# A change to a kernel

A Trainium2 kernel in raw Bass. Each change is traced through the code before it is run; then its result is given, and at the end why.

## The inputs

The reference program's inputs, by name, type and shape:

~~~text
x: float32 [128, 64, 256]
adj: float32 [128, 64, 64]
L0_gnn_W: float32 [256, 256]
L0_gnn_a: float32 [512, 1]
L0_ffn_Wg: float32 [256, 8]
L0_ffn_bg: float32 [8]
L0_ffn_W1: float32 [8, 256, 512]
L0_ffn_W3: float32 [8, 256, 512]
L0_ffn_W2: float32 [8, 512, 256]
~~~

## The kernel

This version passes the check below. Parts that the changes do not touch are left out, as marked.

~~~python
from contextlib import ExitStack
import concourse.bass as bass
from concourse import mybir
F32 = mybir.dt.float32
F16 = mybir.dt.float16
I32 = mybir.dt.int32
ALU = mybir.AluOpType
ACT = mybir.ActivationFunctionType
AX_X = mybir.AxisListType.X
RMAX = bass.bass_isa.ReduceOp.max
P = 128
class Chain:
    def __init__(self, eng, sem, per_round):
        self.eng, self.sem, self.per_round, self.n = eng, sem, per_round, 0
    def begin(self, rnd):
        self.base, self.n = rnd * self.per_round, 0
    def tick(self, ins):
        ins.then_inc(self.sem, 1)
        self.n += 1
    def settle(self):
        self.eng.wait_ge(self.sem, self.base + self.n)
    def link(self, ins):
        self.tick(ins)
        self.settle()
    def end(self):
        assert self.n == self.per_round, (self.n, self.per_round)
def after(eng, semaphore, value):
    if not (isinstance(value, int) and value <= 0):
        eng.wait_ge(semaphore, value)
class Group:
    def __init__(self, q, k):
        self.q, k = (q + k // 4, k % 4) if k // 4 else (q, k)
        self.number, self.pair = 4 * self.q + k, 2 * self.q + k // 2
        self.slot4, self.slot2, self.pair_slot = k, k % 2, k // 2
        self.known = isinstance(self.q, int)
    def exists(self, n):
        return not self.known or 0 <= self.number < n
def gat_moe_kernel(nc, x, adj, gat_w, gat_a, wg, bg, w1, w3, w2, out):
    NB, S, D = x.shape
    NE, _, HID = w1.shape
    T = NB * S
    KD, KH = D // P, HID // P
    G = 4
    H = 2
    NH = G // H
    NG = T // (G * P)
    NPAIR = NG // 2
    assert S == 64 and D == 256 and NE == 8 and NPAIR == NE
    TOPK = 2
# ... lines 50 to 56 stand in the diff
    assert (NT - 3) % UNROLL == 0
    WM = KD * HID
    WE = 6 * WM
    assert KH * D == WM
# ... lines 61 to 65 left out
    OOB = float(4 * T)
    x_rows = x.rearrange("b s d -> (b s) d")
    out_rows = out.rearrange("b s d -> (b s) d")
    x_v = x_rows.rearrange("(g j p) d -> g p j d", j=G, p=P)
    out_v = out_rows.rearrange("(g j p) d -> g p j d", j=G, p=P)
    adj_v = adj.rearrange("(g b) s t -> g s b t", b=2 * G)
    w1_v = w1.rearrange("e (k p) n -> e p k n", p=P)
# ... lines 73 to 80 stand in the diff
        def bank(name):
            return ctx.enter_context(nc.psum_tensor(name, [P, 512], F32))
        def sem(name):
            return ctx.enter_context(nc.semaphore(name))
        def sems(name, n=2):
            return [sem(f"{name}{i}") for i in range(n)]
# ... lines 87 to 90 left out
        lower = sb("lower", [P, P], F16)
        ones16 = sb("ones16", [P, P], F16)
# ... lines 93 to 116 left out
        xs = [sb(f"xs{i}", [P, G, D]) for i in range(4)]
# ... lines 118 to 122 left out
        nm2 = [sb(f"nm2{i}", [P, G]) for i in range(2)]
# ... lines 124 to 126 left out
        ve2, rs2 = ([b[1 - i][:, G:2 * G] for i in range(2)] for b in (ve, rs))
        nmr2 = [sb(f"nmr2{i}", [P, G]) for i in range(2)]
        xT = [sb(f"xT{i}", [P, H, KD, P]) for i in range(NH)]
        whs = [sb(f"whs{i}", [P, G, D + 2]) for i in range(2)]
# ... lines 131 to 138 left out
        exh = [sb(f"exh{i}", [P, H, D]) for i in range(NH)]
        uu = [sb(f"uu{i}", [P, H, D]) for i in range(NH)]
        x1s = [sb(f"x1s{i}", [P, G, D]) for i in range(2)]
        wgatT = x1s[0][:, 0:KD, :]
        rows = [sb(f"rows{i}", [P, 2 * G, ROW]) for i in range(2)]
# ... lines 144 to 164 left out
        ones8 = sb("ones8", [P, NE])
        cum = sb("cum", [P, NE])
        ef = sb("ef", [P, NT])
        jt = sb("jt", [P, NT])
# ... lines 169 to 171 left out
        woff = sb("woff", [P, (NT + 1) // 4, UNROLL + 1], I32)
        trev = sb("trev", [P, NT])
        sc = sb("sc", [P, 3, NE])
        isc = sb("isc", [P, NE, 3], I32)
        ihb = sb("ihb", [P, NE], I32)
        tsc = sb("tsc", [P, 3, NT])
        tsel = wst[:, :, 0:NT]
        xr = [rows[1][:, 2 * i:2 * i + 2, :] for i in range(4)]
        xhi = [rows[0][:, i, 0:D].bitcast(F16).rearrange("p (k t) -> p k t", k=KD) for i in range(2)]
        xlo = [rows[0][:, 2 + i, 0:D].bitcast(F16).rearrange("p (k t) -> p k t", k=KD) for i in range(2)]
        sil = [xs[0][:, 2 * i:2 * i + 2, :].rearrange("p a b -> p (a b)") for i in range(2)]
# ... lines 183 to 194 stand in the diff
        metas = [sb(f"metas{i}", [P, 2, META]) for i in range(2)]
        yidx = [sb(f"yidx{i}", [P, 2], I32) for i in range(4)]
        banks = [bank(f"bank{i}") for i in range(8)]
        ps_t1, ps_t2, ps_e, ps_l = banks[0], banks[1], banks[2], banks[3]
        ps_wh, ps_h = banks[4:6], banks[6:8]
        ps_a, ps_b, ps_y = banks[0:2], banks[2:4], banks[4:6]
# ... lines 201 to 204 left out
        pool_set = sem("pool_set")
        dve_set = sem("dve_set")
# ... lines 207 to 210 left out
        x_loaded = sems("x_loaded", 4)
        adj_loaded = sems("adj_loaded")
# ... lines 213 to 223 left out
        rstd_ready = sem("rstd_ready")
# ... lines 225 to 236 left out
        att_done = sem("att_done")
        ex_ready = sem("ex_ready")
        u_ready = sem("u_ready")
        x1_ready = sem("x1_ready")
# ... lines 241 to 248 left out
        sel_ready = sem("sel_ready")
        rank_done = sem("rank_done")
        ps_l_read = sem("ps_l_read")
# ... lines 252 to 258 stand in the diff
        w_loaded = sem("w_loaded")
        wmax_ready = sem("wmax_ready")
        wmaxa_ready = sem("wmaxa_ready")
        wscale_ready = sem("wscale_ready")
        whi_ready = sem("whi_ready")
        wlo_ready = sem("wlo_ready")
        cnt_ready = sem("cnt_ready")
        pads_written = sem("pads_written")
# ... lines 267 to 273 stand in the diff
        slots_ready = sem("slots_ready")
        mchain = sem("mchain")
        meta_copied = sem("meta_copied")
        a_done = sems("a_done")
        sil_ready = sems("sil_ready")
        b_done = sems("b_done")
        h_ready = sems("h_ready")
        hhi_ready = sems("hhi_ready")
# ... lines 282 to 292 stand in the diff
        def run_steps(eng, step):
            for k in range(-2, 6):
                step(0, k)
            with eng.Fori(1, NG // 4 - 1) as q:
# ... lines 297 to 302 left out
        def _(sp):
            sp.dma_start(wgat[:], gat_w.rearrange("(k p) n -> p k n", p=P)).then_inc(small_loaded, 16)
# ... lines 305 to 307 left out
            sp.dma_start(wg_sb[:], wg.rearrange("(k p) n -> p k n", p=P)).then_inc(small_loaded, 16)
            sp.dma_start(bg_sb[:], bg.rearrange("(a e) -> a e", a=1)).then_inc(small_loaded, 16)
            def load_weights(e):
                for m, v in enumerate((w1_v, w3_v, w2_v)):
                    sp.dma_start(wst[:, m, :].rearrange("p (k n) -> p k n", k=v.shape[2]),
                                 v[bass.ds(e, 1)].rearrange("e p k n -> (e p) k n")).then_inc(w_loaded, 16)
            def load_x(g):
                after(sp, u_ready, NH * (g.number - 3))
                sp.dma_start(xs[g.slot4][:], x_v[bass.ds(g.number, 1)].rearrange("a p j d -> (a p) j d"))\
                    .then_inc(x_loaded[g.slot4], 16)
            def load_adj(g):
# ... lines 319 to 335 stand in the diff
                r = sp.value_load(cnti[0:1, e:e + 1], min_val=e * REGION, max_val=e * REGION + T)
                sp.dma_start(disp[bass.ds(r, TP), :].rearrange("(p a) n -> p a n", a=2), padrow[:]).then_inc(pads_written, 16)
            sp.wait_ge(pads_written, 16 * (NE + 1))
            for p in range(4):
                sp.wait_ge(scattered[p], 16 * TOPK * G * NPAIR // 2)
            sp.wait_ge(table_ready, 1)
            def load_rows(t, s, first=False):
# ... lines 343 to 350 stand in the diff
                load_rows(t, t, True)
            with sp.Fori(1, NT // 4) as i:
                for s in range(4):
# ... lines 354 to 374 stand in the diff
            n = [0]
            def put(ins):
                n[0] += 1
                ins.then_inc(pool_set, 1)
            put(v.memset(ident[:], 0.0))
            put(v.memset(eye64[:], 0.0))
            put(v.memset(lower[:], 1.0))
# ... lines 382 to 392 stand in the diff
            v.affine_select(out=eye64[:], in_=eye64[:], compare_op=ALU.not_equal, fill=1.0, base=0,
                            pattern=[[-1, S]], channel_multiplier=1).then_inc(consts_ready, 1)
            pool.wait_ge(consts_ready, 2)
            v.affine_select(out=eye64[:], in_=eye64[:], compare_op=ALU.not_equal, fill=1.0, base=-S,
                            pattern=[[-1, S]], channel_multiplier=1).then_inc(consts_ready, 1)
            v.affine_select(out=lower[:], in_=lower[:], compare_op=ALU.is_gt, fill=0.0, base=0,
                            pattern=[[1, P]], channel_multiplier=-1).then_inc(consts_ready, 1)
            pool.wait_ge(consts_ready, 4)
            def rstds(front, back):
                cols, par = slice(0 if front.exists(NG) else G, 2 * G if back.exists(NG) else G), front.slot2
# ... lines 403 to 407 left out
                if front.exists(NG) or back.exists(NG):
                    v.tensor_tensor(rs[par][:, cols], ve[par][:, cols], half[:, cols], ALU.pow)\
                        .then_inc(rstd_ready, 1)
                if back.exists(NG):
                    pool.wait_ge(rstd_ready, back.number + 4)
                    v.tensor_tensor(nmr2[back.slot2][:], nm2[back.slot2][:], rs2[back.slot2], ALU.mult)\
                        .then_inc(nmr2_ready, 1)
            def dispatch(g, p, j):
# ... lines 416 to 419 left out
                for k in range(TOPK):
                    v.indirect_dma_start(disp, bass.IndirectOffsetOnAxis(ap=idx[g.pair_slot][k][:, j:j + 1], axis=0),
                                         rows[g.pair_slot][:, j, :], None, bounds_check=PADROW - 1,
                                         oob_is_err=False).then_inc(scattered[2 * g.pair_slot + p], 16)
# ... lines 424 to 427 left out
            def step(q, k):
# ... lines 429 to 442 left out
                else:
# ... lines 444 to 446 left out
                        dispatch(last, 1, 3)
                    if new.exists(NG):
                        dispatch(new, 0, 0)
# ... lines 450 to 469 stand in the diff
            def norm2(g, j):
                if j == 0:
                    act.wait_ge(nmr2_ready, g.number + 1)
                    after(act, scattered[g.slot4], 16 * TOPK * G * g.q)
                v.activation(rows[g.pair_slot][:, g.slot2 * G + j, 0:D], x1s[g.slot2][:, j, :], ACT.Identity,
                             bias=nmr2[g.slot2][:, j:j + 1], scale=rs2[g.slot2][:, j:j + 1]).then_inc(xn2_ready, 1)
# ... lines 476 to 482 stand in the diff
                v.activation(xT[c][:], ps_t1[:].rearrange("p (h k t) -> p h k t", h=H, k=KD), ACT.Copy)\
                    .then_inc(xT_ready, 1)
            def projected(g, j):
                act.wait_ge(wh_done, G * g.number + j + 1)
                after(act, ps_e_read, g.number - 1)
                after(act, att_done, G * (g.number - 2) + j + 1)
                if j == 0:
                    act.wait_ge(rstd_ready, g.number + 1)
                v.activation(whs[g.slot2][:, j, :], ps_wh[j % 2][:, 0:D + 2], ACT.Copy,
                             scale=rs1[g.slot2][:, j:j + 1]).then_inc(whs_ready, 1)
# ... lines 493 to 497 left out
            def xn2_turned(g, c):
                act.wait_ge(t2_done, NH * g.number + c + 1)
# ... lines 500 to 502 left out
            def gate_exp(g):
                act.wait_ge(dlt_ready, g.pair + 1)
                v.activation(exd[:], dlt[:], ACT.Exp).then_inc(exd_ready, 1)
            def split_weights(e, m):
                act.wait_ge(wscale_ready, e + 1)
                v.activation(wall[:, bass.ds(e * WE + 2 * m * WM, WM)], wst[:, m, :], ACT.Copy,
                             scale=sbits[:, bass.ds(e, 1), m:m + 1].rearrange("p a b -> p (a b)").bitcast(F32))\
# ... lines 510 to 542 left out
            def x_high(t, s, first):
                act.wait_ge(xt_done, t + 1)
                if not first:
                    act.wait_ge(b_done[1], t - 1)
                v.activation(xhi[s], ps_xt[:].rearrange("p (k t) -> p k t", k=KD), ACT.Copy).then_inc(xhi_ready, 1)
            def silu(t, c, first):
                if not first:
                    act.wait_ge(h_ready[c], t)
                wait_apart(act, a_done[c], t + 1)
                v.activation(sil[c], ps_a[c][:], ACT.Silu, scale=tsc[:, 0, bass.ds(t, 1)]).then_inc(sil_ready[c], 1)
            def h_high(t, s, c, first):
                act.wait_ge(h_ready[c], t + 1)
                if not first:
# ... lines 556 to 569 stand in the diff
                if more:
                    x_high(t + 2, s, False)
                if not last:
                    silu(t + 1, 0, False)
# ... lines 574 to 587 stand in the diff
                for k in range(UNROLL):
# ... lines 589 to 603 stand in the diff
            v.memset(ones16[:], 1.0).then_inc(dve_set, 1)
            v.memset(ones1[:], 1.0).then_inc(dve_set, 1)
            v.memset(means[:], 1.0 / D).then_inc(dve_set, 1)
            for b in range(2):
# ... lines 608 to 613 stand in the diff
            dve.wait_ge(bg_done, 1)
            v.tensor_copy(bgb[:], banks[6][:, 0:NE].unsqueeze(1).to_broadcast([P, 2 * G, NE])).then_inc(bgb_ready, 1)
            dve.wait_ge(cm_done, 1)
            v.tensor_tensor(waug[:, :, 0:D], wgat[:], banks[7][:, 0:D].unsqueeze(1).to_broadcast([P, KD, D]),
                            ALU.subtract).then_inc(wc_ready, 1)
            for k in range(KD):
# ... lines 620 to 627 stand in the diff
                    c.settle()
                    if nm is not None:
                        c.tick(v.tensor_tensor(sm[:, 0, :], st[:, :, 1], st[:, :, 4], ALU.add))
                    c.tick(v.tensor_tensor(sm[:, 1, :], st[:, :, 1], st[:, :, 4], ALU.subtract))
                    c.tick(v.tensor_tensor(sm[:, 2, :], st[:, :, 2], st[:, :, 5], ALU.add))
                for c, st, sm, ve, scale, ready, nm in sets:
                    c.settle()
                    if nm is not None:
                        c.tick(v.tensor_scalar(nm[:], sm[:, 0, :], -0.5, None, ALU.mult))
                    c.tick(v.tensor_scalar(sm[:, 4, :], sm[:, 2, :], scale / D, EPS * scale, ALU.mult, ALU.add))
                    c.tick(v.scalar_tensor_tensor(out=sm[:, 3, :], in0=sm[:, 1, :], scalar=0.25 * scale,
                                                  in1=sm[:, 1, :], op0=ALU.mult, op1=ALU.mult))
                for c, st, sm, ve, scale, ready, nm in sets:
                    c.settle()
                    v.tensor_tensor(ve, sm[:, 3, :], sm[:, 4, :], ALU.add).then_inc(ready, 1)
# ... lines 643 to 646 left out
            def stats1(g, j):
                if j == 0:
                    c1.begin(g.number)
                    dve.wait_ge(x_loaded[g.slot4], 16 * (g.q + 1))
                c1.tick(v.bn_stats(st1[:, j, :], xs[g.slot4][:, j, :]))
            def stats2(g, j):
                if j == 0:
                    c2.begin(g.number)
                dve.wait_ge(x1_ready, NH * g.number + j // H + 1)
                c2.tick(v.bn_stats(st2[:, j, :], x1s[g.slot2][:, j, :]))
            def penalty(g):
                p = g.slot2
                dve.wait_ge(adj_loaded[p], 16 * (2 * g.q + g.pair_slot + 1))
# ... lines 660 to 679 left out
            def inverse(g):
                dve.wait_ge(aexp_ready, G * (g.number + 1))
                c3.tick(v.reciprocal(ainv[:], asum[:]))
            def attention(g):
                c3.settle()
                after(dve, att_done, G * (g.number - 1))
                for b in range(2):
                    h = slice(b * S, (b + 1) * S)
                    v.tensor_tensor(pblk[g.slot2][h, :, h], pex[h, :, :],
                                    ainv[h, :].unsqueeze(2).to_broadcast([S, G, S]), ALU.mult).then_inc(pblk_ready, 1)
                c3.end()
            def residual(g, c):
# ... lines 692 to 703 stand in the diff
                if front.exists(NG):
                    after(dve, rstd_ready, front.number - 1)
                    sets.append((c1, st1, sm1, ve1[front.slot2], 1.0, var1_ready, None))
                if back.exists(NG):
                    sets.append((c2, st2, sm2, ve2[back.slot2], 1.0 / (XS * XS), var2_ready, nm2[back.slot2]))
                variances(sets)
            cT = Chain(dve, chaint, 0)
            cT.begin(0)
            def inverse_scales():
                dve.wait_ge(hbits_ready, NE)
                cT.tick(v.tensor_scalar(isc[:], sbits[:], -1.0, 254.0 * 2 ** 23, ALU.mult, ALU.add))
                cT.link(v.tensor_scalar(ihb[:], hbits[:], -1.0, 254.0 * 2 ** 23, ALU.mult, ALU.add))
                iscf, hbf_, ihbf = isc[:].bitcast(F32), hbits[:].bitcast(F32), ihb[:].bitcast(F32)
                cT.tick(v.tensor_scalar(sc[:, 0, :], iscf[:, :, 0], 1.0 / XS, None, ALU.mult))
# ... lines 718 to 730 stand in the diff
                dve.wait_ge(lg_done, 2 * NH * (it + 1))
                logits = ps_l[:, 0:2 * G * NE].rearrange("p (j e) -> p j e", j=2 * G)
                v.scalar_tensor_tensor(out=lg[:], in0=logits, scalar=1.0 / XS, in1=bgb[:], op0=ALU.mult, op1=ALU.add)\
                    .then_inc(ps_l_read, 1)
                dve.wait_ge(ps_l_read, it + 1)
                c4.link(v.tensor_reduce(m1[:], lg[:], AX_X, ALU.max))
                c4.link(v.tensor_tensor(eq[:], lg[:], m1[:].unsqueeze(2).to_broadcast([P, 2 * G, NE]), ALU.is_equal))
                c4.link(v.tensor_tensor(hit[:], eq[:], rev[:], ALU.mult))
                meta = rows[g.pair_slot][:, :, D:ROW]
                c4.link(v.tensor_reduce(meta[:, :, 0], hit[:], AX_X, ALU.max))
                c4.link(v.tensor_tensor(oh[0][:], rev[:], meta[:, :, 0:1].to_broadcast([P, 2 * G, NE]), ALU.is_equal))
                c4.link(v.scalar_tensor_tensor(out=lg2[:], in0=oh[0][:], scalar=-3e38, in1=lg[:], op0=ALU.mult,
                                               op1=ALU.add))
                c4.link(v.tensor_reduce(m2[:], lg2[:], AX_X, ALU.max))
                v.tensor_tensor(dlt[:], m2[:], m1[:], ALU.subtract).then_inc(dlt_ready, 1)
                c4.link(v.tensor_tensor(eq[:], lg2[:], m2[:].unsqueeze(2).to_broadcast([P, 2 * G, NE]), ALU.is_equal))
                c4.link(v.tensor_tensor(hit[:], eq[:], rev[:], ALU.mult))
                c4.link(v.tensor_reduce(r2[:], hit[:], AX_X, ALU.max))
                c4.link(v.tensor_tensor(oh[1][:], rev[:], r2[:].unsqueeze(2).to_broadcast([P, 2 * G, NE]), ALU.is_equal))
                v.tensor_tensor(sel[:], oh[0][:], oh[1][:], ALU.add).then_inc(sel_ready, 1)
                c4.end()
# ... lines 752 to 758 stand in the diff
                c5.link(v.tensor_scalar(den[:], exd[:], 1.0, None, ALU.add))
                c5.link(v.reciprocal(meta[:, :, 1], den[:]))
                c5.tick(v.tensor_tensor(meta[:, :, 2], meta[:, :, 1], exd[:], ALU.mult))
                v.tensor_scalar(tok[:], tok[:], float(2 * G * P), None, ALU.add).then_inc(meta_ready, 1)
                dve.wait_ge(rank_done, it + 1)
                rank = ps_e[:, R0:R0 + 2 * G * NE].rearrange("p (j e) -> p j e", j=2 * G)
                c5.link(v.tensor_tensor(slot[:], rank, cnt[:].unsqueeze(1).to_broadcast([P, 2 * G, NE]), ALU.add))
                v.tensor_tensor(cnt[:], cnt[:], ps_e[:, R1:R1 + NE], ALU.add).then_inc(ranks_read, 1)
                for k in range(TOPK):
                    v.tensor_tensor(pick[k][:], slot[:], oh[k][:], ALU.mult).then_inc(picked, 1)
                dve.wait_ge(picked, TOPK * (it + 1))
                for p in range(2):
                    after(dve, scattered[2 * g.pair_slot + p], 16 * TOPK * G * g.q)
                for k in range(TOPK):
                    with nc.allow_low_precision("row numbers are whole and below 2^24"):
                        v.tensor_reduce(idx[g.pair_slot][k][:], pick[k][:], AX_X, ALU.add).then_inc(meta_ready, 1)
                c5.end()
            def weights_max(it):
                dve.wait_ge(w_loaded, 48 * (it + 1))
                if not (isinstance(it, int) and it == 0):
                    dve.wait_ge(wmaxa_ready, it)
                v.tensor_reduce(wmax[:], wst[:], AX_X, ALU.max, apply_absolute_value=True).then_inc(wmax_ready, 1)
            def weights_scale(it):
                cw.begin(it)
                dve.wait_ge(wmaxa_ready, it + 1)
# ... lines 784 to 787 left out
                v.tensor_scalar(sbits[:, bass.ds(it, 1), :].rearrange("p a b -> p (a b)"), ebf[:], -1.0,
                                268.0 * 2 ** 23, ALU.mult, ALU.add).then_inc(wscale_ready, 1)
# ... lines 790 to 793 left out
            def weights_low(it, m):
                dve.wait_ge(whi_ready, 3 * it + m + 1)
# ... lines 796 to 800 left out
            def step(q, k):
# ... lines 802 to 820 left out
                if not odd and Group(q, k - 2).exists(NG):
                    weights_low(Group(q, k - 2).pair, 2)
                if here.exists(NG):
                    inverse(here)
                if not odd and Group(q, k - 4).exists(NG):
                    place(Group(q, k - 4))
# ... lines 827 to 834 stand in the diff
                    penalty(front)
                if back.exists(NG):
# ... lines 837 to 842 left out
                if odd and Group(q, k - 3).exists(NG):
                    route(Group(q, k - 3))
# ... lines 845 to 858 left out
            cT.link(v.tensor_tensor_scan(cum[:], ones8[:], ntf[:], 0.0, ALU.mult, ALU.add))
            cT.tick(v.tensor_scalar(ef[:], tio[:], cum[:, 0:1], None, ALU.is_ge))
            cT.link(v.tensor_scalar(tmp[:, 0:NT], tio[:], cum[:, 0:1], ntf[:, 0:1], ALU.is_ge, ALU.mult))
            cT.link(v.tensor_tensor(jt[:], tio[:], tmp[:, 0:NT], ALU.subtract))
            for e in range(1, NE):
                cT.tick(v.scalar_tensor_tensor(out=ef[:], in0=tio[:], scalar=cum[:, e:e + 1], in1=ef[:],
                                               op0=ALU.is_ge, op1=ALU.add))
                cT.link(v.tensor_scalar(tmp[:, 0:NT], tio[:], cum[:, e:e + 1], ntf[:, e:e + 1], ALU.is_ge, ALU.mult))
                cT.link(v.tensor_tensor(jt[:], jt[:], tmp[:, 0:NT], ALU.subtract))
            cT.link(v.tensor_scalar(rowf[:], ef[:], float(REGION), None, ALU.mult))
# ... lines 869 to 874 stand in the diff
            quads = tmp[:].rearrange("p (i k) -> p i k", k=UNROLL)
            nq = (NT + 1) // UNROLL
            for k in range(UNROLL - 1):
                cT.tick(v.tensor_scalar(woff[:, :, k], quads[:, :, k], float(WE), None, ALU.mult))
            cT.tick(v.tensor_scalar(woff[:, 0:nq - 1, UNROLL - 1], quads[:, 0:nq - 1, UNROLL - 1], float(WE), None,
                                    ALU.mult))
            cT.link(v.tensor_scalar(woff[:, 0:nq - 1, UNROLL], quads[:, 1:nq, 0], float(WE), None, ALU.mult))
            v.tensor_scalar(ef[:], tmp[:, 0:NT], 0.0, None, ALU.add).then_inc(table_ready, 1)
            dve.wait_ge(table_ready, 1)
            for m in range(3):
                cT.tick(v.tensor_scalar(tsc[:, m, :], ef[:], 0.0, sc[:, m, 0:1], ALU.is_equal, ALU.mult))
            for e in range(1, NE):
                for m in range(3):
                    cT.tick(v.tensor_scalar(tsel[:, m, :], ef[:], float(e), sc[:, m, e:e + 1], ALU.is_equal, ALU.mult))
# ... lines 889 to 895 stand in the diff
                dve.wait_ge(xr_loaded[s4], 16 * (i + 1))
                v.tensor_copy(metas[s][:], xr[s4][:, :, D:ROW]).then_inc(meta_copied, 1)
            def x_low(t, s):
# ... lines 899 to 924 stand in the diff
                dve.wait_ge(b_done[c], t + 1)
                if not first:
                    dve.wait_ge(hlo_ready[c], t)
                v.scalar_tensor_tensor(out=hh[c], in0=ps_b[c][:], scalar=tsc[:, 1, bass.ds(t, 1)], in1=sil[c],
                                       op0=ALU.mult, op1=ALU.mult).then_inc(h_ready[c], 1)
            def h_low(t, s, c):
# ... lines 931 to 943 stand in the diff
                s = k % 2
# ... lines 945 to 955 stand in the diff
            x_low(0, 0)
            meta_copy(0, 0, 0, 0, True)
# ... lines 958 to 964 stand in the diff
            for k in range(UNROLL):
                step(k, 0, k, first=True)
            with dve.Fori(1, (NT - 3) // UNROLL) as i:
                for k in range(UNROLL):
# ... lines 969 to 989 stand in the diff
            last.then_inc(cm_done, 1)
            pe.wait_ge(wc_ready, 1)
# ... lines 992 to 996 left out
            for m in range(KD):
                for k in range(KD):
                    last = v.matmul(ps_wh[m][:, 0:2], wgatT[:, k, m * P:(m + 1) * P], avec[:, :, k],
# ... lines 1000 to 1006 stand in the diff
                if g.slot2 == 1:
                    after(pe, ranks_read, Group(g.q, g.slot4 - 5).pair + 1)
                pe.wait_ge(pen_ready, g.number + 1)
                for j in range(G):
                    last = v.matmul(ps_e[:, j * S:(j + 1) * S],
                                    adjs[p][:, 2 * j:2 * j + 2, :].rearrange("s b t -> s (b t)"), ident[0:S, 0:S],
                                    start=(j == 0), stop=False, skip_group_check=True)
                last.then_inc(pen_done, 1)
                pe.wait_ge(diag_ready, g.number + 1)
# ... lines 1016 to 1027 stand in the diff
                after(pe, xT_ready, NH * g.number + c)
                for h in range(H):
                    for k in range(KD):
                        last = v.transpose(ps_t1[:, (h * KD + k) * P:(h * KD + k + 1) * P],
                                           xs[g.slot4][:, H * c + h, k * P:(k + 1) * P], ident[:])
                last.then_inc(t1_done, 1)
            def project(g, j):
                pe.wait_ge(xT_ready, NH * g.number + j // H + 1)
                after(pe, whs_ready, G * g.number + j - 1)
# ... lines 1037 to 1040 left out
            def turn_xn2(g, c):
                pe.wait_ge(xn2_ready, G * g.number + H * (c + 1))
# ... lines 1043 to 1048 left out
            def logits(g, c):
                pe.wait_ge(xn2T_ready, NH * g.number + c + 1)
# ... lines 1051 to 1058 left out
            def ranks(g):
# ... lines 1060 to 1064 left out
                for i in range(1, n):
                    v.matmul(ps_e[:, R0 + i * NE:R0 + n * NE], ones16[:],
                             sel[:, 0:n - i, :].rearrange("p j e -> p (j e)"), start=False, stop=(i == n - 1),
                             skip_group_check=True)
# ... lines 1069 to 1101 left out
            pe.wait_ge(table_ready, 1)
            pe.wait_ge(wlo_ready, 3 * NE)
            def x_turn(t, s4, i, first):
                pe.wait_ge(xr_loaded[s4], 16 * (i + 1))
# ... lines 1106 to 1112 left out
            def product(s, w, base, c, bank, done):
                for h in range(2):
                    dst = bank[:, h * TP:(h + 1) * TP]
                    col = (2 * c + h) * P
# ... lines 1117 to 1122 left out
                last.then_inc(done, 1)
# ... lines 1124 to 1132 left out
            def down(t, s, w, first):
                pe.wait_ge(hlo_ready[0], t + 1)
                pe.wait_ge(hlo_ready[1], t + 1)
                if not first:
                    pe.wait_ge(yr_ready[0], t - 1)
                    pe.wait_ge(yr_ready[1], t - 1)
# ... lines 1139 to 1196 left out
~~~

## The check

Each version is built for the chip and then run in the instruction-level simulator with its race detector on. The run must end, and the outputs must be finite and agree with the reference within bounds. A version can fail by a data race, a semaphore race, a deadlock, NaN or inf, wrong values, a read of memory that it has not written, or a refusal by the build. The simulator fills memory that was never written with NaN and refuses most reads of bytes that still belong to an earlier tile.

## Change 1, to the kernel above

~~~diff
--- before.py
+++ after.py
@@ -50,7 +50,7 @@
     TP = 2 * P
     REGION = T + TP
     PADROW = NE * REGION
-    META = 6
+    META = 4
     ROW = D + META
     NT = TOPK * T // TP + NE - 1
     UNROLL = 4
@@ -73,8 +73,6 @@
     w3_v = w3.rearrange("e (k p) n -> e p k n", p=P)
     w2_v = w2.rearrange("e (k p) n -> e p k n", p=P)
     disp = nc.dram_tensor("disp", [PADROW + TP, ROW], F32).ap()
-    ybuf = nc.dram_tensor("ybuf", [TOPK * T, D], F32).ap()
-    y_v = ybuf.rearrange("(k g j p) d -> k g p j d", k=TOPK, j=G, p=P)
     with ExitStack() as ctx:
         def sb(name, shape, dt=F32):
             return ctx.enter_context(nc.sbuf_tensor(name, shape, dt))
@@ -183,12 +181,11 @@
         hh = [xs[1][:, 2 * i:2 * i + 2, :].rearrange("p a b -> p (a b)") for i in range(2)]
         hhi = [exh[i][:].rearrange("p a b -> p (a b)").bitcast(F16).rearrange("p (k t) -> p k t", k=KH) for i in range(2)]
         hlo = [uu[i][:].rearrange("p a b -> p (a b)").bitcast(F16).rearrange("p (k t) -> p k t", k=KH) for i in range(2)]
-        yr = [x1s[i // 2][:, 2 * (i % 2):2 * (i % 2) + 2, :] for i in range(4)]
-        xpart = [xs[2][:, 2 * i:2 * i + 2, :] for i in range(2)]
-        back_to_x = [sb(f"back_to_x{i}", [P, 2, 2]) for i in range(2)]
-        y0s = xs
-        y1s = [x1s[0][:], x1s[1][:], whs[0][:, :, 0:D], whs[1][:, :, 0:D]]
-        second = [sb(f"second{i}", [P, 2]) for i in range(2)]
+        yr = [xs[2][:, 2 * i:2 * i + 2, :] for i in range(2)]
+        xg = [xs[3][:, 2 * i:2 * i + 2, :] for i in range(2)]
+        minus16 = sb("minus16", [1, H * D], F16)
+        before = sb("before", [P, NT])
+        need = sb("need", [P, NT], I32)
         scale_probe = sb("scale_probe", [P, 1])
         gsel = [sb(f"gsel{i}", [P, 2, 2]) for i in range(2)]
         gate = [sb(f"gate{i}", [P, 2]) for i in range(2)]
@@ -252,7 +249,6 @@
         ranks_read = sem("ranks_read")
         chain5 = sem("chain5")
         meta_ready = sem("meta_ready")
-        way_ready = sem("way_ready")
         picked = sem("picked")
         hbits_ready = sem("hbits_ready")
         scattered = sems("scattered", 4)
@@ -267,7 +263,8 @@
         table_ready = sem("table_ready")
         scales_ready = sem("scales_ready")
         xr_loaded = sems("xr_loaded", 4)
-        xpart_ready = sems("xpart_ready")
+        x1_stored = sems("x1_stored")
+        xg_loaded = sems("xg_loaded")
         xt_done = sem("xt_done")
         xhi_ready = sem("xhi_ready")
         xlo_ready = sem("xlo_ready")
@@ -282,11 +279,7 @@
         hlo_ready = sems("hlo_ready")
         y_done = sem("y_done")
         yr_ready = sems("yr_ready")
-        y_stored = sems("y_stored", 4)
-        f_y0 = sems("f_y0", 4)
-        f_y1 = sems("f_y1", 4)
-        f_done = sem("f_done")
-        f_stored = sems("f_stored", 4)
+        y_stored = sems("y_stored")
         def wait_apart(eng, s, value):
             eng.wait_ge(s, value)
             eng.sem_inc(passed, 1)
@@ -319,17 +312,23 @@
                 after(sp, pen_done, g.number - 1)
                 sp.dma_start(adjs[g.slot2][:], adj_v[bass.ds(g.number, 1)].rearrange("a s b t -> (a s) b t"))\
                     .then_inc(adj_loaded[g.slot2], 16)
+            def store_x1(g):
+                sp.wait_ge(x1_ready, NH * (g.number + 1))
+                sp.dma_start(out_v[bass.ds(g.number, 1)].rearrange("a p j d -> (a p) j d"), x1s[g.slot2][:])\
+                    .then_inc(x1_stored[g.slot2], 16)
             def step(q, k):
                 here = Group(q, k)
                 if Group(q, k + 2).exists(NG):
                     load_x(Group(q, k + 2))
+                if Group(q, k - 2).exists(NG):
+                    store_x1(Group(q, k - 2))
                 if Group(q, k + 1).exists(NG):
                     load_adj(Group(q, k + 1))
                 if k % 2 == 0 and here.exists(NG):
                     after(sp, wlo_ready, 3 * here.pair)
                     load_weights(here.pair)
             run_steps(sp, step)
-            sp.wait_ge(pool_set, 11)
+            sp.wait_ge(pool_set, 12)
             sp.dma_start(disp[PADROW:PADROW + TP, :].rearrange("(p a) n -> p a n", a=2), padrow[:]).then_inc(pads_written, 16)
             sp.wait_ge(cnt_ready, 1)
             for e in range(NE):
@@ -343,8 +342,6 @@
                 if not first:
                     sp.wait_ge(xt_done, t - 3)
                     sp.wait_ge(meta_copied, t - 3)
-                    sp.wait_ge(xpart_ready[0], t - 3)
-                    sp.wait_ge(xpart_ready[1], t - 3)
                 r = sp.value_load(rowi[0:1, bass.ds(t, 1)], min_val=0, max_val=PADROW)
                 sp.dma_start(xr[s], disp[bass.ds(r, TP), :].rearrange("(a p) n -> p a n", a=2)).then_inc(xr_loaded[s], 16)
             for t in range(4):
@@ -354,21 +351,6 @@
                     load_rows(4 * i + s, s)
             for t in range(NT // 4 * 4, NT):
                 load_rows(t, t % 4)
-            for s in range(4):
-                sp.wait_ge(y_stored[s], 32 * ((NT + 3 - s) // 4))
-            for j in range(2):
-                sp.wait_ge(yr_ready[j], NT)
-            def final_load(i, s, first=False):
-                g = 4 * i + s
-                if not first:
-                    sp.wait_ge(f_stored[s], 16 * i)
-                sp.dma_start(y0s[s][:], y_v[0, bass.ds(g, 1)].rearrange("a p j d -> (a p) j d")).then_inc(f_y0[s], 16)
-                sp.dma_start(y1s[s], y_v[1, bass.ds(g, 1)].rearrange("a p j d -> (a p) j d")).then_inc(f_y1[s], 16)
-            for s in range(4):
-                final_load(0, s, True)
-            with sp.Fori(1, NG // 4) as i:
-                for s in range(4):
-                    final_load(i, s)
         @block.gpsimd
         def _(pool):
             v = nc.gpsimd
@@ -382,11 +364,12 @@
             put(v.iota(rev[:], [[0, 2 * G], [-1, NE]], base=NE, channel_multiplier=0, allow_small_or_imprecise_dtypes=True))
             put(v.iota(tok[:], [[P, 2 * G]], base=0, channel_multiplier=1, allow_small_or_imprecise_dtypes=True))
             put(v.iota(tio[:], [[1, NT]], base=0, channel_multiplier=0, allow_small_or_imprecise_dtypes=True))
+            put(v.iota(before[:, 1:NT].rearrange("p (a b) -> p a b", b=2), [[32, NT // 2], [0, 2]], base=0, channel_multiplier=0, allow_small_or_imprecise_dtypes=True))
             put(v.iota(cnt[:], [[REGION, NE]], base=0, channel_multiplier=0, allow_small_or_imprecise_dtypes=True))
             put(v.iota(eio[:], [[REGION, NE]], base=0, channel_multiplier=0, allow_small_or_imprecise_dtypes=True))
             put(v.memset(half[:], -0.5))
             put(v.memset(padrow[:], 0.0))
-            pool.wait_ge(pool_set, 10)
+            pool.wait_ge(pool_set, 11)
             put(v.memset(padrow[:, :, D + 3:D + 4], OOB))
             v.affine_select(out=ident[:], in_=ident[:], compare_op=ALU.not_equal, fill=1.0, base=0,
                             pattern=[[-1, P]], channel_multiplier=1).then_inc(consts_ready, 1)
@@ -450,20 +433,39 @@
                         dispatch(new, 0, 1)
                     rstds(front2, back)
             run_steps(pool, step)
-            def scatter(t, s):
+            def gather(t):
                 pool.wait_ge(slots_ready, t + 1)
+                if t >= 2:
+                    pool.wait_ge(y_stored[t % 2], 32 * (t // 2))
+                if t == 1 or t == 2:
+                    pool.wait_ge(y_stored[(t - 1) % 2], 32)
+                if t >= 3:
+                    done = pool.value_load(need[0:1, t:t + 1], min_val=32, max_val=32 * NT)
+                    wait_apart(pool, y_stored[(t - 1) % 2], done)
                 for j in range(2):
-                    wait_apart(pool, yr_ready[j], t + 1)
-                    v.indirect_dma_start(ybuf, bass.IndirectOffsetOnAxis(ap=yidx[s][:, j:j + 1], axis=0), yr[s][:, j, :],
-                                         None, bounds_check=TOPK * T - 1, oob_is_err=False).then_inc(y_stored[s], 16)
-            with pool.Fori(0, NT // 4) as i:
-                for s in range(4):
-                    scatter(4 * i + s, s)
-            for t in range(NT // 4 * 4, NT):
-                scatter(t, t % 4)
+                    v.indirect_dma_start(xg[t % 2][:, j, :], None, out_rows,
+                                         bass.IndirectOffsetOnAxis(ap=yidx[t % 4][:, j:j + 1], axis=0),
+                                         bounds_check=T - 1, oob_is_err=False).then_inc(xg_loaded[t % 2], 16)
+            def scatter(t):
+                for j in range(2):
+                    pool.wait_ge(yr_ready[j], t + 1)
+                    v.indirect_dma_start(out_rows, bass.IndirectOffsetOnAxis(ap=yidx[t % 4][:, j:j + 1], axis=0),
+                                         yr[t % 2][:, j, :], None, bounds_check=T - 1,
+                                         oob_is_err=False).then_inc(y_stored[t % 2], 16)
+            pool.wait_ge(table_ready, 1)
+            for p in range(2):
+                pool.wait_ge(x1_stored[p], 16 * NG // 2)
+            gather(0)
+            for t in range(NT):
+                scatter(t)
+                if t + 1 < NT:
+                    gather(t + 1)
+            for p in range(2):
+                pool.wait_ge(y_stored[p], 32 * ((NT + 1 - p) // 2))
         @block.scalar
         def _(act):
             v = nc.scalar
+            act.wait_ge(dve_set, 11)
             for k in range(KD):
                 act.wait_ge(wT_done, k + 1)
                 v.activation(wgatT[:, k, :], banks[k][:, 0:D], ACT.Copy).then_inc(wT_copied, 1)
@@ -476,7 +478,8 @@
             def attended_exp(g, c):
                 after(act, u_ready, NH * g.number + c - 1)
                 act.wait_ge(att_done, G * g.number + H * (c + 1))
-                v.activation(exh[c][:], ps_h[c][:].rearrange("p (h d) -> p h d", h=H), ACT.Exp).then_inc(ex_ready, 1)
+                v.activation(exh[c][:], ps_h[c][:].rearrange("p (h d) -> p h d", h=H), ACT.Exp,
+                             bias=ones8[:, 0:1]).then_inc(ex_ready, 1)
             def x_turned(g, c):
                 act.wait_ge(t1_done, NH * g.number + c + 1)
                 after(act, wh_done, G * (g.number - 1) + H * (c + 1))
@@ -556,14 +559,6 @@
                     act.wait_ge(y_done, t - 1)
                 v.activation(hhi[s][:, 2 * c:2 * c + 2, :], hh[c].rearrange("p (k t) -> p k t", k=2), ACT.Copy)\
                     .then_inc(hhi_ready[c], 1)
-            def x_part(t, s, s4, first=False):
-                act.wait_ge(slots_ready, t + 1)
-                if not first:
-                    act.wait_ge(yr_ready[0], t - 1)
-                    act.wait_ge(yr_ready[1], t - 1)
-                for j in range(2):
-                    v.activation(xpart[s][:, j, :], xr[s4][:, j, 0:D], ACT.Identity, bias=back_to_x[s][:, 1, j:j + 1],
-                                 scale=back_to_x[s][:, 0, j:j + 1]).then_inc(xpart_ready[j], 1)
             act.wait_ge(scales_ready, 1)
             def step(t, k, first=False, more=True, last=False):
                 s = k % 2
@@ -574,14 +569,12 @@
                     h_high(t + 1, 1 - s, 0, first and k == 0)
                     silu(t + 1, 1, False)
                     h_high(t + 1, 1 - s, 1, first and k == 0)
-                    x_part(t + 1, 1 - s, (k + 1) % 4, first and k == 0)
             x_high(0, 0, True)
             x_high(1, 1, True)
             silu(0, 0, True)
             h_high(0, 0, 0, True)
             silu(0, 1, True)
             h_high(0, 0, 1, True)
-            x_part(0, 0, 0, True)
             for k in range(UNROLL):
                 step(k, k, first=True)
             with act.Fori(1, (NT - 3) // UNROLL) as i:
@@ -589,15 +582,6 @@
                     step(UNROLL * i + k, k)
             step(NT - 3, 0)
             step(NT - 2, 1, more=False)
-            def final_store(i, s):
-                act.wait_ge(f_done, 4 * i + s + 1)
-                act.dma_start(out_v[bass.ds(4 * i + s, 1)].rearrange("a p j d -> (a p) j d"), xs[s][:])\
-                    .then_inc(f_stored[s], 16)
-            with act.Fori(0, NG // 4) as i:
-                for s in range(4):
-                    final_store(i, s)
-            for s in range(4):
-                act.wait_ge(f_stored[s], 16 * (NG // 4))
         @block.vector
         def _(dve):
             v = nc.vector
@@ -608,6 +592,7 @@
                 v.memset(same_batch[b * S:(b + 1) * S, b * S:(b + 1) * S], 1.0).then_inc(dve_set, 1)
                 v.memset(same_batch[b * S:(b + 1) * S, (1 - b) * S:(2 - b) * S], 0.0).then_inc(dve_set, 1)
             v.memset(ones8[:], 1.0).then_inc(dve_set, 1)
+            v.memset(minus16[:], -1.0).then_inc(dve_set, 1)
             v.memset(pblk[0][:], 0.0).then_inc(dve_set, 1)
             v.memset(pblk[1][:], 0.0).then_inc(dve_set, 1)
             dve.wait_ge(small_loaded, 64)
@@ -620,8 +605,8 @@
                 dve.wait_ge(wa_done, k + 1)
                 v.tensor_scalar(waug[:, k, D:D + 2], ps_wh[k][:, 0:2], -1.0, None, ALU.mult).then_inc(waug_ready, 1)
             dve.wait_ge(consts_ready, 4)
-            dve.wait_ge(pool_set, 11)
-            dve.wait_ge(dve_set, 10)
+            dve.wait_ge(pool_set, 12)
+            dve.wait_ge(dve_set, 11)
             dve.wait_ge(bgb_ready, 1)
             def variances(sets):
                 for c, st, sm, ve, scale, ready, nm in sets:
@@ -692,12 +677,13 @@
                 p = g.slot2
                 if c == 0:
                     after(dve, xn2_ready, G * (g.number - 1))
+                    after(dve, x1_stored[p], 16 * (2 * g.q + g.slot4 // 2))
                 dve.wait_ge(ex_ready, NH * g.number + c + 1)
                 v.scalar_tensor_tensor(out=uu[c][:], in0=exh[c][:], scalar=1.0, in1=xs[g.slot4][:, H * c:H * (c + 1), :],
                                        op0=ALU.min, op1=ALU.add).then_inc(u_ready, 1)
                 dve.wait_ge(u_ready, NH * g.number + c + 1)
                 v.scalar_tensor_tensor(out=x1s[p][:, H * c:H * (c + 1), :],
-                                       in0=ps_h[c][:].rearrange("p (h d) -> p h d", h=H), scalar=0.0, in1=uu[c][:],
+                                       in0=ps_h[c][:].rearrange("p (h d) -> p h d", h=H), scalar=-1.0, in1=uu[c][:],
                                        op0=ALU.max, op1=ALU.add).then_inc(x1_ready, 1)
             def norm_variances(front, back):
                 sets = []
@@ -718,13 +704,6 @@
                 cT.tick(v.scalar_tensor_tensor(out=sc[:, 1, :], in0=iscf[:, :, 1], scalar=1.0 / XS, in1=hbf_,
                                                op0=ALU.mult, op1=ALU.mult))
                 cT.link(v.tensor_tensor(sc[:, 2, :], iscf[:, :, 2], ihbf, ALU.mult))
-            def way_back(g):
-                after(dve, scattered[g.slot4], 16 * TOPK * G * g.q)
-                dve.wait_ge(rstd_ready, g.number + 4)
-                meta = rows[g.pair_slot][:, g.slot2 * G:(g.slot2 + 1) * G, D:ROW]
-                v.reciprocal(meta[:, :, 4], rs2[g.slot2]).then_inc(way_ready, 1)
-                v.tensor_scalar(meta[:, :, 5], nm2[g.slot2][:], -1.0, -1.0, ALU.mult, ALU.add)\
-                    .then_inc(way_ready, 1)
             def route(g):
                 it = g.pair
                 c4.begin(it)
@@ -752,7 +731,6 @@
             def place(g):
                 it = g.pair
                 c5.begin(it)
-                dve.wait_ge(way_ready, 4 * (it + 1))
                 meta = rows[g.pair_slot][:, :, D:ROW]
                 dve.wait_ge(exd_ready, it + 1)
                 c5.tick(v.tensor_copy(meta[:, :, 3], tok[:]))
@@ -827,8 +805,6 @@
                 if back.exists(NG):
                     stats2(back, 0)
                     stats2(back, 1)
-                if Group(q, k - 2).exists(NG):
-                    way_back(Group(q, k - 2))
                 if here.exists(NG):
                     attention(here)
                 if front.exists(NG):
@@ -869,6 +845,8 @@
             cT.link(v.scalar_tensor_tensor(out=rowf[:], in0=jt[:], scalar=float(TP), in1=rowf[:], op0=ALU.mult,
                                            op1=ALU.add))
             cT.tick(v.tensor_scalar(rowi[:], rowf[:], float(PADROW), None, ALU.min))
+            cT.link(v.tensor_scalar(jt[:], jt[:], 0.0, 32.0, ALU.is_equal, ALU.mult))
+            cT.tick(v.tensor_tensor(need[:], jt[:], before[:], ALU.add))
             cT.tick(v.tensor_scalar(trev[:], ef[:], -1.0, float(NE), ALU.mult, ALU.add))
             cT.link(v.tensor_scalar(tmp[:, 0:NT], ef[:], float(NE - 1), None, ALU.min))
             cT.link(v.memset(woff[:], 0))
@@ -889,7 +867,7 @@
                 cT.settle()
                 cT.link(v.tensor_tensor(tsc[:], tsc[:], tsel, ALU.add))
             v.tensor_copy(scale_probe[:], tsc[:, 0, 0:1]).then_inc(scales_ready, 1)
-            cm = Chain(dve, mchain, 7)
+            cm = Chain(dve, mchain, 4)
             def meta_copy(t, s, s4, i, first=False):
                 if not first:
                     dve.wait_ge(slots_ready, t - 1)
@@ -899,26 +877,20 @@
                 dve.wait_ge(xhi_ready, t + 1)
                 v.tensor_tensor(xlo[s], ps_xt[:].rearrange("p (k t) -> p k t", k=KD), xhi[s],
                                 ALU.subtract).then_inc(xlo_ready, 1)
-            def slots(t, s, k, i, first=False):
+            def slots(t, s, k, first=False):
                 cm.begin(t)
                 dve.wait_ge(meta_copied, t + 1)
                 if not first:
-                    dve.wait_ge(xpart_ready[0], t - 1)
-                    dve.wait_ge(xpart_ready[1], t - 1)
-                after(dve, y_stored[k], 32 * i)
-                m0, mg0, mg1, mt, dev, mean = (metas[s][:, :, k] for k in range(META))
-                for n, col in enumerate((dev, mean)):
-                    cm.tick(v.scalar_tensor_tensor(out=back_to_x[s][:, n, :], in0=m0, scalar=trev[:, bass.ds(t, 1)],
-                                                   in1=col, op0=ALU.is_equal, op1=ALU.mult))
-                cm.tick(v.tensor_scalar(second[s][:], m0, trev[:, bass.ds(t, 1)], None, ALU.not_equal))
+                    dve.wait_ge(yr_ready[0], t - 1)
+                    dve.wait_ge(yr_ready[1], t - 1)
+                m0, mg0, mg1, mt = (metas[s][:, :, k] for k in range(META))
                 cm.tick(v.scalar_tensor_tensor(out=gsel[s][:, 0, :], in0=m0, scalar=trev[:, bass.ds(t, 1)], in1=mg0,
                                                op0=ALU.is_equal, op1=ALU.mult))
                 cm.link(v.scalar_tensor_tensor(out=gsel[s][:, 1, :], in0=m0, scalar=trev[:, bass.ds(t, 1)], in1=mg1,
                                                op0=ALU.not_equal, op1=ALU.mult))
                 cm.link(v.tensor_tensor(gate[s][:], gsel[s][:, 0, :], gsel[s][:, 1, :], ALU.add))
                 cm.tick(v.tensor_scalar(gate[s][:], gate[s][:], tsc[:, 2, bass.ds(t, 1)], None, ALU.mult))
-                v.scalar_tensor_tensor(out=yidx[k][:], in0=second[s][:], scalar=float(T), in1=mt, op0=ALU.mult,
-                                       op1=ALU.add).then_inc(slots_ready, 1)
+                v.tensor_copy(yidx[k][:], mt).then_inc(slots_ready, 1)
                 cm.end()
             def hidden(t, c, first):
                 dve.wait_ge(sil_ready[c], t + 1)
@@ -931,13 +903,14 @@
                 dve.wait_ge(hhi_ready[c], t + 1)
                 v.tensor_tensor(hlo[s][:, 2 * c:2 * c + 2, :], hh[c].rearrange("p (k t) -> p k t", k=2),
                                 hhi[s][:, 2 * c:2 * c + 2, :], ALU.subtract).then_inc(hlo_ready[c], 1)
-            def y_row(t, s, k, i):
+            def y_row(t, s, n):
                 dve.wait_ge(y_done, t + 1)
-                after(dve, y_stored[k], 32 * i)
+                after(dve, y_stored[s], 32 * n)
+                dve.wait_ge(xg_loaded[s], 32 * n + 32)
+                dve.wait_ge(mchain, 4 * t + 4)
                 for j in range(2):
-                    dve.wait_ge(xpart_ready[j], t + 1)
-                    v.scalar_tensor_tensor(out=yr[k][:, j, :], in0=ps_y[s][:, j * D:(j + 1) * D],
-                                           scalar=gate[s][:, j:j + 1], in1=xpart[s][:, j, :], op0=ALU.mult,
+                    v.scalar_tensor_tensor(out=yr[s][:, j, :], in0=ps_y[s][:, j * D:(j + 1) * D],
+                                           scalar=gate[s][:, j:j + 1], in1=xg[s][:, j, :], op0=ALU.mult,
                                            op1=ALU.add).then_inc(yr_ready[j], 1)
             dve.wait_ge(xn2_ready, G * NG)
             def step(t, i, k, first=False, more=True):
@@ -945,11 +918,11 @@
                 if more:
                     x_low(t + 2, s)
                 if not (first and k == 0):
-                    y_row(t - 1, 1 - s, (k - 1) % 4, i + (k - 1) // 4)
+                    y_row(t - 1, 1 - s, 2 * i + (k - 1) // 2)
                 if more:
                     meta_copy(t + 2, s, (k + 2) % 4, i + (k + 2) // 4)
                 hidden(t + 1, 0, False)
-                slots(t + 1, 1 - s, (k + 1) % 4, i + (k + 1) // 4, first and k == 0)
+                slots(t + 1, 1 - s, (k + 1) % 4, first and k == 0)
                 h_low(t + 1, 1 - s, 0)
                 hidden(t + 1, 1, False)
                 h_low(t + 1, 1 - s, 1)
@@ -958,7 +931,7 @@
             x_low(1, 1)
             meta_copy(1, 1, 1, 0, True)
             hidden(0, 0, True)
-            slots(0, 0, 0, 0, True)
+            slots(0, 0, 0, True)
             h_low(0, 0, 0)
             hidden(0, 1, True)
             h_low(0, 0, 1)
@@ -969,21 +942,14 @@
                     step(UNROLL * i + k, i, k)
             step(NT - 3, (NT - 3) // UNROLL, 0)
             step(NT - 2, (NT - 3) // UNROLL, 1, more=False)
-            y_row(NT - 2, 1, (NT - 2) % 4, (NT - 2) // 4)
-            y_row(NT - 1, 0, (NT - 1) % 4, (NT - 1) // 4)
-            def final_sum(i, s):
-                dve.wait_ge(f_y0[s], 16 * (i + 1))
-                dve.wait_ge(f_y1[s], 16 * (i + 1))
-                v.tensor_tensor(xs[s][:], xs[s][:], y1s[s], ALU.add).then_inc(f_done, 1)
-            with dve.Fori(0, NG // 4) as i:
-                for s in range(4):
-                    final_sum(i, s)
+            y_row(NT - 2, 1, (NT - 2) // 2)
+            y_row(NT - 1, 0, (NT - 1) // 2)
         @block.tensor
         def _(pe):
             v = nc.tensor
             pe.wait_ge(consts_ready, 4)
             pe.wait_ge(small_loaded, 64)
-            pe.wait_ge(dve_set, 10)
+            pe.wait_ge(dve_set, 11)
             v.matmul(banks[6][:, 0:NE], ones1[:], bg_sb[:], start=True, stop=True).then_inc(bg_done, 1)
             for k in range(KD):
                 last = v.matmul(banks[7][:, 0:D], means[:], wgat[:, k, :], start=(k == 0), stop=(k == KD - 1))
@@ -1000,7 +966,7 @@
                                     start=(k == 0), stop=(k == KD - 1))
                 last.then_inc(wa_done, 1)
             pe.wait_ge(waug_ready, KD)
-            pe.wait_ge(dve_set, 10)
+            pe.wait_ge(dve_set, 11)
             def penalties(g):
                 p = g.slot2
                 after(pe, ps_e_read, g.number)
@@ -1016,12 +982,13 @@
                 v.matmul(ps_e[:, 0:G * S], same_batch[:], diag[:].rearrange("p j s -> p (j s)"),
                          start=False, stop=True, skip_group_check=True).then_inc(bc_done, 1)
             def attend(g, j):
+                if j % H == 0:
+                    after(pe, x1_ready, NH * g.number + j // H - 1)
+                    v.matmul(ps_h[j // H][:], ones16[0:1, :], minus16[:], start=True, stop=False, skip_group_check=True)
                 if j == 0:
                     pe.wait_ge(pblk_ready, 2 * (g.number + 1))
-                if j % H == 0:
-                    after(pe, x1_ready, NH * g.number + j // H - 1)
                 v.matmul(ps_h[j // H][:, (j % H) * D:(j % H + 1) * D], pblk[g.slot2][:, j, :], whs[g.slot2][:, j, 0:D],
-                         start=True, stop=True).then_inc(att_done, 1)
+                         start=False, stop=True, skip_group_check=True).then_inc(att_done, 1)
             def turn_x(g, c):
                 if c == 0:
                     pe.wait_ge(x_loaded[g.slot4], 16 * (g.q + 1))
~~~

### Trace

1. Hunks in order.
 - META 6→4; `ybuf`/`y_v` dropped.
 - `yr` becomes two halves of xs[2], `xg` two halves of xs[3]; new `minus16` [1,512] F16, `before` [P,NT] F32, `need` [P,NT] I32; `back_to_x`, `second`, `xpart` dropped.
 - Semaphores: `way_ready`, `xpart_ready`, `f_*` go; `x1_stored`, `xg_loaded` come; `y_stored` 4→2.
 - SP: `store_x1` writes x1s to `out`; final loads go; pool_set 11→12.
 - Pool: a new iota into `before[:, 1:NT]`; `gather`/`scatter` on `out_rows`.
 - ACT: a dve_set wait, Exp bias `ones8[:, 0:1]`; `x_part` and `final_store` go.
 - DVE: `minus16` memset, x1_stored wait, max with -1.0, `way_back` gone, `need` computed, `slots` and `y_row` rewritten, mchain 7→4 per round.
 - PE: a -1 matmul opens each `ps_h` bank.

2. Constants. NPAIR = NE = 8 gives NG = 16, T = 8192, TP = 256, NT = 64 + 7 = 71. Puts on Pool: ident, eye64, lower, rev, tok, tio, before, cnt, eio, half, padrow make 11, and the OOB memset makes 12, matching `pool.wait_ge(pool_set, 11)` and the 12s. DVE sets: ones16, ones1, means, four same_batch, ones8, minus16, two pblk make 11, matching each wait.

3. ELU arithmetic. ps_h starts at 1·(-1) and then gains h, so it holds h-1. Exp with bias 1 gives exp(h); `scalar=-1.0 ... ALU.max` gives max(h,0)-1; adding min(exp h,1)+x is x + ELU(h). Does the second `attend` of a bank keep the first? `start=True` covers all 512 columns once, then two `start=False` matmuls add to disjoint halves. By the Trainium skill's PSUM page, of these three matmuls only the first_mm one clears the bank's bits, so both add onto -1.

4. The -1 matmul now precedes the pblk_ready wait. For g=5, c=0 the wait is x1_ready ≥ 9, which is x1(4,0), the last reader of bank 6. For c=1 it is 10, x1(4,1). For g=0 the earlier reader is the bgb copy; `penalties(0)` waits pen_ready, and DVE reaches that only after `dve.wait_ge(bgb_ready, 1)`. Whether `penalties(0)` precedes `attend(0)` lies in a left-out step, though the pblk chain needs the penalties first.

5. x1s reuse. `store_x1(g)` waits x1_ready 2(g+1). `residual(g,0)` waits x1_stored[p] ≥ 16(2q + slot4//2): for g=5, 32, meaning groups 1 and 3 stored. Correct count; one new store per parity comes between two successive waits, so no mixing of increments.

6. Did `way_back` carry the wait protecting the row metadata? It waited on scattered[slot4]. `route` writes meta[:, :, 0] after lg_done 2·NH(it+1); logits need xn2T, from xn2, and `norm2` on ACT waits `after(act, scattered[g.slot4], ...)` for both groups of the pair. That chain supplies the order.

7. Pool loop. `gather(0)` waits both x1_stored at 128, so every x1 is in `out`, and reads of xs[2], xs[3] by `residual` are done. `scatter(t)` waits yr_ready t+1; `gather(t)` waits y_stored[t%2] ≥ 32(t//2), i.e. scatter t-2 landed. That frees xg[t%2], since yr of t-2 preceded its scatter.
 `y_row` indices: t-1=0 → n=0; t-1=3 (i=1,k=0) → 2-1=1; last, 70 → n=35. Each equals t//2. mchain per round: two gsel, two gate, 4; `dve.wait_ge(mchain, 4 * t + 4)` covers the gate.
 yidx[k] reuse by slots(t): yr_ready ≥ t-1 means y_row(t-2), which waited for scatter t-4. No cycle: slots(t+1) needs y_row(t-1) and meta_copy(t+1), both issued earlier on DVE. Closing waits: 32·36 and 32·35, right for 71 tiles.

8. Can a gather miss a token still being scattered by t-1? Within an expert tokens are distinct; a new expert's first tile has jt = 0. need[3] is 32 or 64, on parity 0: 64 is tile 2 landed. need[4]: before 32, +32 = 64 is tile 3. need[5]: 64 or 96, tile 4. Tiles 1 and 2 wait 32 outright. The base value is already reached, because gather(t-1) waited for scatter t-3. The scheme holds.

9. Who writes `before`? The iota writes `before[:, 1:NT]`, 70 columns as 35×2, values 0,0,32,32,…. Column 0 is outside that slice. The reader is `cT.tick(v.tensor_tensor(need[:], jt[:], before[:], ALU.add))`, all 71 columns, column 0 included.
 Is column 0 set elsewhere? `before` is a new `sb` allocation, with no alias; the only other line naming it is the declaration. Left-out lines are unchanged ones, so none can name it. The puts are all counted (12) and so are the DVE memsets on `dve_set` (11), so no hidden initialiser exists.
 Column 0 is therefore unwritten SBUF on 128 partitions, filled with NaN, and this add reads it on every run. need[:, 0] is never loaded, since `value_load` runs only for t ≥ 3, so no output value depends on it. The read itself happens regardless.

10. Does anything fail earlier? The add follows the group phase; steps 3 to 6 found nothing there. Operands: all three [P,71], F32 in and I32 out; the zero iota step is only a repeat. `ones8` and `minus16` are covered by dve_set waits on ACT and PE. OOB rows leave xg holding old values, which were written.

11. Weighing. Ordering, counts and arithmetic of the new gather/scatter close. The one certain fault is the read of `before[:, 0:1]`, met on every schedule when DVE builds the tables, before any expert tile is finished. It would be harmless in value, so a pass is conceivable only if the check ignores NaN read into an unused integer column. The forecast is a failure as a read of never-written memory.

Verdict before the run: it reads memory that it has not written, or goes out of bounds (chance of passing: 14 in 100).

### Result

The version read memory that it had not written, or went out of bounds.

~~~text
RuntimeError: Attempt to read data for sbuf tensor before (id: 116) accessed memory that's partially uninitialized
~~~

## Trying a fix

Step 9 found it: the message's `before`, partially uninitialized, lacks column 0, which the `need` add reads. The repair can keep that column out; narrowing the add to `1:NT` suffices, since `value_load` starts at column 3, and leaves every semaphore count alone.

~~~diff
--- before.py
+++ after.py
@@ -847,5 +847,5 @@
             cT.tick(v.tensor_scalar(rowi[:], rowf[:], float(PADROW), None, ALU.min))
             cT.link(v.tensor_scalar(jt[:], jt[:], 0.0, 32.0, ALU.is_equal, ALU.mult))
-            cT.tick(v.tensor_tensor(need[:], jt[:], before[:], ALU.add))
+            cT.tick(v.tensor_tensor(need[:, 1:NT], jt[:, 1:NT], before[:, 1:NT], ALU.add))
             cT.tick(v.tensor_scalar(trev[:], ef[:], -1.0, float(NE), ALU.mult, ALU.add))
             cT.link(v.tensor_scalar(tmp[:, 0:NT], ef[:], float(NE - 1), None, ALU.min))
~~~

The add now reads only the 70 columns that the iota wrote, and every column that `gather` loads from `need` is still produced. No tick, semaphore count or space total changes. The remaining risk is a later fault that the stop hid: the expert loop, with gathers and scatters both on `out_rows`, had not yet run, and the race detector may object there. A pass is the likelier outcome. Chance of passing: 77 in 100.

The patched version passed the check.

The pass confirms that column 0 of `before` was the fault and that nothing behind it fails the check; the patched version was not run on a chip. The patch cures the fault, adds no wait and gives up only `need[:, 0]`, which nothing loads. Writing column 0 of `before` ahead of the add would also remove the fault; that was not run.

## Why change 1 failed

The rule is the check's own: an add like this one may not read memory that the version has not written, whether or not a result depends on it. Nothing protected these lines before the change, because `before` and `need` are new with it.

On a chip (not run), the failing add would put an arbitrary value in `need[:, 0]`, which nothing loads. The code thus shows that only the checker objects.

The trace in hindsight. The forecast was right. Step 9 decided it: the iota range against the whole-tensor read, with the put and memset counts excluding a hidden initialiser. Step 4 left the order of `penalties(0)` and `attend(0)` to an unprinted step. The patched version keeps the gather/scatter scheme, the -1 matmul and the removal of `way_back`, so its pass settles that doubt for the simulator; no chip run does. The trace named no second fault, and the patched run showed none.

To carry over. When a new table is filled through a slice, compare the slice with every operand that reads the table, including columns whose result is never used, because the checker judges the read and not its effect.
